# A change to a kernel

A Trainium2 kernel in raw Bass for eight cores. Each change is traced through the code before it is run; then its result is given, and at the end why.

## The inputs

From the reference program:

~~~python
kernel_name = 'mk_adj_resnorm_d2_adj_r2_c2de1d'
~~~

The reference program's inputs, by name, type and shape, before any split over the cores:

~~~text
x: float32 [128, 64, 512]
adj: float32 [64, 64]
L0_gnn_W_lang: float32 [512, 512]
L0_gnn_W_grav: float32 [512, 512]
L0_gnn_W_V: float32 [512, 512]
L0_gnn_W_O: float32 [512, 512]
L0_gnn_gate_logit: float32 []
L0_gnn_log_sigma: float32 []
L1_gnn_bias: float32 [512]
~~~

## The kernel

This version passes the check below. Parts that the changes do not touch are left out, as marked.

~~~python
from contextlib import ExitStack
import concourse.bass as bass
from concourse import mybir
CORES = 8
GRAPHS, NODES, DIM = 128, 64, 512
PART = 128
TOKENS = GRAPHS * NODES // CORES
BLOCK = 512
NB = TOKENS // BLOCK
TPB = BLOCK // PART
TILES = TOKENS // PART
DC = DIM // PART
SQUARE = 32
QUADRANTS = PART // SQUARE
WARM_UP = 8
SMALL_COLS = 2 * NODES + 2
EPS = 1e-8
LN_EPS = 1e-5
LANG, GRAV = 0, 1
Z_FILLS = 2 * DC
M_FILL = NB * Z_FILLS
Y_FILL = M_FILL + DC
OUT_ON_DVE = (7,)
OUT_ON_ACT = tuple(t for t in range(TILES) if t not in OUT_ON_DVE)
STORED_BY_ACT = (6,)
WHOLE_TILES = (6, 7)
LANG_STEPS = ("TURN_A TURN_B SUM_1 SUM_2 SUM_3 SUM_4 SUM_5 SUM_6 SUM_7 SUM WHOLE_A WHOLE DIAG SQ SQ_MAX POSITIVE TURNED "
              "ROWS COLS DEG DEG_MAX DEG_INV FACTOR SCALED").split()
GRAV_STEPS = ("TURN_A TURN_B SUM_1 SUM_2 SUM_3 SUM_4 SUM_5 SUM_6 SUM_7 SUM WHOLE_A WHOLE DIAG SQ TURNED ROWS DIST MASKED "
              "DEG DEG_MAX DEG_INV FACTOR SCALED").split()
K_STEPS = "K_SUM K_TURNED".split()
def build(nc, x, xT, w_langT, w_gravT, w_v, w_oT, small, bias, out):
    fp32, fp32r = mybir.dt.float32, mybir.dt.float32r
    ALU, ACT, AX = mybir.AluOpType, mybir.ActivationFunctionType, mybir.AxisListType
    x_blk = x.rearrange("(s t p) d -> s p t d", t=TPB, p=PART)
    out_tile = out.rearrange("(t p) d -> t p d", p=PART)
    with ExitStack() as ctx:
        def sb(name, shape, dt=fp32):
            return ctx.enter_context(nc.sbuf_tensor(name, shape, dt))
        def sem(name):
            return ctx.enter_context(nc.semaphore(name))
        stage = [sb(f"stage{n}", [PART, DC, DIM]) for n in range(4)]
        lang_raw, hT_raw0, grav_raw, hT_raw1 = stage
        v_raw, o_raw = lang_raw, hT_raw0
        x_in = [grav_raw, hT_raw1]
        o_blk = [v_raw, o_raw]
        def split_pair(name):
            return sb(f"{name}_hi", [PART, DC, DIM], fp32r), sb(f"{name}_lo", [PART, DC, DIM], fp32r)
        lang_hi, lang_lo = split_pair("lang")
        grav_hi, grav_lo = split_pair("grav")
        v_hi, v_lo = split_pair("v")
        o_hi, o_lo = split_pair("o")
        hT_split = [split_pair(f"hT{b}") for b in range(NB)]
        hT_hi, hT_lo = [p[0] for p in hT_split], [p[1] for p in hT_split]
# ... lines 55 to 63 left out
        S = [sb(f"S{w}", [PART, TPB, NODES]) for w in range(2)]
        D = [sb(f"D{w}", [PART, TPB, NODES]) for w in range(2)]
        scale_turned = [sb(f"scale_turned{w}", [PART, TPB, SQUARE]) for w in range(2)]
        scale_cols = [sb(f"scale_cols{w}", [PART, TPB, NODES]) for w in range(2)]
        K = sb("K", [PART, TPB, NODES])
        K_turned = sb("K_turned", [PART, TPB, NODES])
        KT = sb("KT", [PART, TPB, PART])
# ... lines 71 to 95 left out
        ring = [ctx.enter_context(nc.psum_tensor(f"ring{b}", [PART, BLOCK], fp32)) for b in range(4)]
        gram = [ctx.enter_context(nc.psum_tensor(f"gram{w}", [PART, TPB, 2, PART], fp32)) for w in range(2)]
        gram_bank = [gram[w][:, 2 * p:2 * p + 2, :, :].rearrange("p t l n -> p (t l n)")
                     for w in range(2) for p in range(2)]
        mix_bank = gram_bank + [ring[0][:, :], ring[1][:, :]] + gram_bank[:2]
        attend_bank = [ring[2][:, :], ring[3][:, :]]
        def fill_bank(n):
            if n in (DC, DC + 1):
                return gram_bank[2 + n - DC]
            if n >= Y_FILL:
                return ring[(n - Y_FILL) % 2][:, :]
            return ring[n % 4][:, :]
        def bank_before(n):
            earlier = [m for m in range(n) if m not in (DC, DC + 1) and m % 4 == n % 4]
            return earlier[-1]
        lang_loaded = [sem(f"lang_loaded{c}") for c in range(DC)]
        hT0_loaded = [sem(f"hT0_loaded{c}") for c in range(DC)]
        grav_loaded = [sem(f"grav_loaded{c}") for c in range(DC)]
        hT1_loaded = [sem(f"hT1_loaded{c}") for c in range(DC)]
        v_loaded = [sem(f"v_loaded{c}") for c in range(DC)]
        o_loaded = [sem(f"o_loaded{c}") for c in range(DC)]
        small_loaded = sem("small_loaded")
# ... lines 118 to 127 left out
        filled = sem("filled")
        taken_hi = sem("taken_hi")
        taken_lo = sem("taken_lo")
# ... lines 131 to 161 left out
        GRAV_HI = (2, 6, 7, 8)
        HT0_LO = (2, 5, 7, 9)
        GRAV_LO = (3, 10, 11, 12)
        NEG_C_DONE, SCALARS_DONE = 2, 4
        POOL_CONSTANTS, MASK_DONE, W1_DONE = 3, 6, 8
        def z_number(b, w, j):
            return b * Z_FILLS + w * DC + j
        def gram_number(b, w):
            return 2 * b + w
        def lang_at(b, name):
            return len(LANG_STEPS) * b + LANG_STEPS.index(name) + 1
        def grav_at(b, name):
            return len(GRAV_STEPS) * b + GRAV_STEPS.index(name) + 1
        def k_at(b, name):
            return len(K_STEPS) * b + K_STEPS.index(name) + 1
        def low_square(q, m):
            dst = KT[q * SQUARE:(q + 1) * SQUARE, :, m * SQUARE:(m + 1) * SQUARE]
            src = K_turned[m * SQUARE:(m + 1) * SQUARE, :, q % 2 * SQUARE:(q % 2 + 1) * SQUARE]
            return dst, src
        def scale_square(w, q, m):
            dst = scale_cols[w][q * SQUARE:(q + 1) * SQUARE, :, m % 2 * SQUARE:(m % 2 + 1) * SQUARE]
            return dst, scale_turned[w][m * SQUARE:(m + 1) * SQUARE, :, :]
        block = ctx.enter_context(nc.Block())
        @block.sync
        def _(sp):
            def load_first(c):
                sp.dma_start(lang_raw[:, c, :], w_langT[c * PART:(c + 1) * PART, :]).then_inc(lang_loaded[c], 16)
                sp.dma_start(hT_raw0[:, c, :], xT[0, c]).then_inc(hT0_loaded[c], 16)
            def load_grav(c):
                sp.dma_start(grav_raw[:, c, :], w_gravT[c * PART:(c + 1) * PART, :]).then_inc(grav_loaded[c], 16)
# ... lines 192 to 200 left out
            for c in range(DC):
                sp.dma_start(hT_raw1[:, c, :], xT[1, c]).then_inc(hT1_loaded[c], 16)
            sp.wait_ge(split_lo, LANG_HT0)
            for c in range(DC):
                sp.dma_start(v_raw[:, c, :], w_v[c * PART:(c + 1) * PART, :]).then_inc(v_loaded[c], 16)
                sp.dma_start(o_raw[:, c, :], w_oT[c * PART:(c + 1) * PART, :]).then_inc(o_loaded[c], 16)
            sp.wait_ge(split_lo, GRAV_SPLIT)
# ... lines 208 to 221 left out
        def _(pe):
            def three_pass(dst, terms, done):
                last = None
                for n, (a_hi, a_lo, b_hi, b_lo) in enumerate(terms):
                    pe.matmul(dst, a_hi, b_hi, start=n == 0, stop=False)
                    pe.matmul(dst, a_hi, b_lo, start=False, stop=False)
                    last = pe.matmul(dst, a_lo, b_hi, start=False, stop=n == len(terms) - 1)
                last.then_inc(done, 1)
            def z_fill(b, w, j):
                n = z_number(b, w, j)
                w_hi, w_lo = ((lang_hi, lang_lo), (grav_hi, grav_lo))[w]
                if n not in (DC, DC + 1):
                    pe.wait_ge(taken_lo, bank_before(n) + 1)
                sl = slice(j * PART, (j + 1) * PART)
                begun = n in (DC, DC + 1)
                for k in range(1 if begun else 0, DC):
                    if b == 0 and j == 0:
                        pe.wait_ge(split_lo, GRAV_LO[k])
                    if b == 1 and w == 0 and j == 0:
                        pe.wait_ge(split_lo_pool, k + 1)
                    pe.matmul(fill_bank(n), w_hi[:, k, sl], hT_hi[b][:, k, :], start=k == 0, stop=False)
                    pe.matmul(fill_bank(n), w_hi[:, k, sl], hT_lo[b][:, k, :], start=False, stop=False)
                    last = pe.matmul(fill_bank(n), w_lo[:, k, sl], hT_hi[b][:, k, :], start=False, stop=k == DC - 1)
                last.then_inc(filled, 1)
            def gram_fill(b, w):
                if b == 0 and w == GRAV:
                    pe.wait_ge(taken_lo, DC + 2)
                if b > 0 and w == LANG:
                    pe.wait_ge(lang_step, lang_at(b - 1, "WHOLE"))
                if b > 0 and w == GRAV:
                    pe.wait_ge(grav_step, grav_at(b - 1, "WHOLE"))
                for k in range(DC):
                    pe.wait_ge(taken_lo, z_number(b, w, k) + 1)
                    for t in range(TPB):
                        sl = slice(t * PART, (t + 1) * PART)
                        last = pe.matmul(gram[w][:, t, :, :], zT[:, k, w, 0, sl], zT[:, k, w, :, sl],
                                         start=k == 0 and t % 2 == 0, stop=k == DC - 1, skip_group_check=True)
                last.then_inc(gram_filled, 1)
            def m_fill(i):
                n = M_FILL + i
                pe.wait_ge(taken_lo, n - DC + 1)
                if i == 0:
                    pe.wait_ge(split_lo_pool, 3 * DC)
                sl = slice(i * PART, (i + 1) * PART)
                three_pass(fill_bank(n), [(v_hi[:, k, sl], v_lo[:, k, sl], o_hi[:, k, :], o_lo[:, k, :])
                                          for k in range(DC)], filled)
            def y_fill(t):
                n = Y_FILL + t
                if t >= 2:
                    pe.wait_ge(taken_lo, n - 1)
                b, sl = t // TPB, slice(t % TPB * PART, (t % TPB + 1) * PART)
                for c in range(DC):
                    if t == 0:
                        pe.wait_ge(taken_lo, M_FILL + max(c + 1, 2))
                    pe.matmul(fill_bank(n), hT_hi[b][:, c, sl], M_hi[:, c, :], start=c == 0, stop=False)
                    pe.matmul(fill_bank(n), hT_hi[b][:, c, sl], M_lo[:, c, :], start=False, stop=False)
                    last = pe.matmul(fill_bank(n), hT_lo[b][:, c, sl], M_hi[:, c, :], start=False, stop=c == DC - 1)
                last.then_inc(filled, 1)
            def attend(t):
# ... lines 281 to 289 left out
                pe.wait_ge(kt_lo_ready, b + 1)
                pe.wait_ge(taken_lo, Y_FILL + t + 1)
                pe.matmul(dst, KT_hi[b][:, c, :], y_hi[t], start=False, stop=False, skip_group_check=True)
                pe.matmul(dst, KT_hi[b][:, c, :], y_lo[t], start=False, stop=False, skip_group_check=True)
# ... lines 294 to 310 left out
            def first_z():
                for k in range(DC):
                    pe.wait_ge(lang_hi_ready, k + 1)
                    pe.wait_ge(split_hi, HT0_HI[k])
                    for j in range(DC):
                        sl = slice(j * PART, (j + 1) * PART)
                        pe.matmul(fill_bank(j), lang_hi[:, k, sl], hT_hi[0][:, k, :], start=k == 0, stop=False)
                    pe.wait_ge(split_lo, HT0_LO[k])
                    for j in range(DC):
                        sl = slice(j * PART, (j + 1) * PART)
                        pe.matmul(fill_bank(j), lang_hi[:, k, sl], hT_lo[0][:, k, :], start=False, stop=False)
                        last = pe.matmul(fill_bank(j), lang_lo[:, k, sl], hT_hi[0][:, k, :], start=False, stop=k == DC - 1)
                        if k == DC - 1:
                            last.then_inc(filled, 1)
                    if k == 0:
                        pe.wait_ge(split_lo, GRAV_LO[0])
                        for j in range(2):
                            bank, sl = fill_bank(z_number(0, GRAV, j)), slice(j * PART, (j + 1) * PART)
                            pe.matmul(bank, grav_hi[:, 0, sl], hT_hi[0][:, 0, :], start=True, stop=False)
                            pe.matmul(bank, grav_hi[:, 0, sl], hT_lo[0][:, 0, :], start=False, stop=False)
                            pe.matmul(bank, grav_lo[:, 0, sl], hT_hi[0][:, 0, :], start=False, stop=False)
            pe.wait_ge(pool_setup, 1)
            for n in range(WARM_UP):
                pe.matmul(ring[0][:, 0:PART], KT[:, 0, :], KT[:, 0, :], start=True, stop=True)
            first_z()
            z_fill(0, GRAV, 0)
            z_fill(0, GRAV, 1)
            gram_fill(0, LANG)
            z_fill(0, GRAV, 2)
            z_fill(0, GRAV, 3)
            z_fill(1, LANG, 0)
            gram_fill(0, GRAV)
            z_fill(1, LANG, 1)
            z_fill(1, LANG, 2)
            z_fill(1, LANG, 3)
            z_fill(1, GRAV, 0)
            gram_fill(1, LANG)
# ... lines 348 to 380 left out
        def _(act):
            def split(raw, hi, c, loaded):
                act.wait_ge(loaded, 16)
                act.activation(hi[:, c, :], raw[:, c, :], ACT.Copy).then_inc(split_hi, 1)
            def take(n, dst):
                act.wait_ge(filled, n + 1)
                act.activation(dst, fill_bank(n), ACT.Copy).then_inc(taken_hi, 1)
            def take_z(b, w, j):
                if b > 0 and j == 0:
                    act.wait_ge(gram_filled, gram_number(b - 1, w) + 1)
                take(z_number(b, w, j), zT[:, j, w, 0, :])
            def take_m(i):
                take(M_FILL + i, M_hi[:, i, :])
            def take_y(t):
                if t == 0:
                    act.wait_ge(gram_filled, 2 * NB)
                take(Y_FILL + t, o[t] if t in WHOLE_TILES else y_hi[t])
            def scale_squares(b, w):
                if w == LANG:
                    act.wait_ge(lang_step, lang_at(b, "TURNED"))
                else:
                    act.wait_ge(grav_step, grav_at(b, "TURNED"))
                for q in range(QUADRANTS):
                    dst, src = scale_square(w, q, q)
                    act.activation(dst, src, ACT.Copy).then_inc(scale_own[w], 1)
            def exponentials(b):
                if b == 0:
                    act.wait_ge(dve_setup, NEG_C_DONE)
                act.wait_ge(grav_step, grav_at(b, "DIST"))
                act.activation(S[GRAV][:, :, :], S[GRAV][:, :, :], ACT.Exp, scale=neg_c[:, 0:1]).then_inc(exp_ready, 1)
            def kt_squares(b):
                if b > 0:
                    act.wait_ge(kt_lo_ready, b)
                act.wait_ge(k_step, k_at(b, "K_TURNED"))
                for q in range(QUADRANTS):
                    dst, src = low_square(q, q)
                    act.activation(dst, src, ACT.Copy).then_inc(kt_diag, 1)
            def kt_high(b):
                act.wait_ge(kt_diag, QUADRANTS * (b + 1))
                act.wait_ge(kt_off, QUADRANTS * (b + 1))
                act.activation(KT_hi[b][:, :, :], KT[:, :, :], ACT.Copy).then_inc(kt_hi_ready, 1)
            def seed_x(t):
                if t % TPB == 0:
                    act.wait_ge(x_loaded[t // TPB], 16)
                if t < 2:
                    act.wait_ge(taken_lo, M_FILL + DC - 2 + t + 1)
                else:
                    act.wait_ge(h1_lo_ready, t - 1)
                act.activation(attend_bank[t % 2], x_tile[t], ACT.Copy).then_inc(x_seeded, 1)
            def seed_bias(t):
                if t == 0:
                    act.wait_ge(bias_loaded, 16)
                    act.wait_ge(lang_step, lang_at(1, "WHOLE"))
                elif t == 2:
                    act.wait_ge(grav_step, grav_at(1, "WHOLE"))
                elif t in (4, 5) and t + 2 not in WHOLE_TILES:
                    act.wait_ge(taken_lo, Y_FILL + t + 3)
                elif t in (4, 5):
                    act.wait_ge(taken_hi, Y_FILL + t + 3)
                elif t >= 6:
                    act.wait_ge(out_ready, OUT_ON_ACT.index(t - 6) + 1)
                act.activation(mix_bank[t], bias_b[:, :], ACT.Copy).then_inc(bias_seeded, 1)
            def h1_high(t):
                dst = o[t] if t in WHOLE_TILES else h1_hi[t]
                act.wait_ge(negated[0], t + 1)
                act.activation(dst, attend_bank[t % 2], ACT.Identity, bias=neg_m[0][:, t:t + 1])\
                    .then_inc(h1_hi_ready, 1)
            def w1_high(t):
                if t == 0:
                    act.wait_ge(pool_setup, W1_DONE)
                dst = W1_whole[:, WHOLE_TILES.index(t), :] if t in WHOLE_TILES else W1_hi[:, t, :]
                act.wait_ge(ln_step[0], t + 1)
                act.activation(dst, W1[:, :], ACT.Copy, scale=rstd[0][:, t:t + 1]).then_inc(w1_hi_ready, 1)
            def out_tile_norm(t):
                act.wait_ge(shifted, t + 1)
                act.activation(o[t], mix_bank[t], ACT.Identity, bias=shift[:, t:t + 1],
                               scale=rstd[1][:, t:t + 1]).then_inc(out_ready, 1)
            def store_tile(t):
                act.wait_ge(out_ready, OUT_ON_ACT.index(t) + 1)
                act.dma_start(out_tile[t], o[t]).then_inc(out_stored, 16)
            def gate_exponentials():
                act.wait_ge(small_loaded, 16)
                act.activation(wtmp[:, 0:1], gate_in, ACT.Exp, scale=-1.0).then_inc(exps_ready, 1)
                act.activation(wtmp[:, 1:2], sigma_in, ACT.Exp, scale=-2.0).then_inc(exps_ready, 1)
# ... lines 465 to 469 left out
            split(grav_raw, grav_hi, 1, grav_loaded[1])
            split(grav_raw, grav_hi, 2, grav_loaded[2])
            gate_exponentials()
            split(grav_raw, grav_hi, 3, grav_loaded[3])
            split(hT_raw1, hT_hi[1], 0, hT1_loaded[0])
            split(hT_raw1, hT_hi[1], 1, hT1_loaded[1])
            take_z(0, LANG, 0)
            take_z(0, LANG, 1)
            take_z(0, LANG, 2)
            take_z(0, LANG, 3)
            split(hT_raw1, hT_hi[1], 2, hT1_loaded[2])
            split(hT_raw1, hT_hi[1], 3, hT1_loaded[3])
            take_z(0, GRAV, 0)
            split(v_raw, v_hi, 0, v_loaded[0])
            split(o_raw, o_hi, 0, o_loaded[0])
            take_z(0, GRAV, 1)
            split(v_raw, v_hi, 1, v_loaded[1])
            split(o_raw, o_hi, 1, o_loaded[1])
            split(v_raw, v_hi, 2, v_loaded[2])
            split(o_raw, o_hi, 2, o_loaded[2])
            split(v_raw, v_hi, 3, v_loaded[3])
            take_z(0, GRAV, 2)
            split(o_raw, o_hi, 3, o_loaded[3])
            take_z(0, GRAV, 3)
            take_z(1, LANG, 0)
            scale_squares(0, LANG)
            take_z(1, LANG, 1)
            take_z(1, LANG, 2)
            take_z(1, LANG, 3)
            scale_squares(0, GRAV)
            exponentials(0)
            take_z(1, GRAV, 0)
            take_z(1, GRAV, 1)
            kt_squares(0)
            kt_high(0)
            take_z(1, GRAV, 2)
            take_z(1, GRAV, 3)
            take_m(0)
            seed_bias(0)
            seed_bias(1)
            take_m(1)
            take_m(2)
            seed_bias(2)
            seed_bias(3)
            seed_x(0)
            scale_squares(1, GRAV)
            take_m(3)
            scale_squares(1, LANG)
            take_y(0)
            seed_x(1)
            exponentials(1)
            take_y(1)
            h1_high(0)
            w1_high(0)
            take_y(2)
            seed_x(2)
            h1_high(1)
            take_y(3)
            w1_high(1)
            seed_x(3)
            kt_squares(1)
            kt_high(1)
            h1_high(2)
            take_y(4)
            w1_high(2)
            seed_x(4)
            h1_high(3)
            take_y(5)
            w1_high(3)
            seed_x(5)
            h1_high(4)
            w1_high(4)
            take_y(6)
            seed_x(6)
            seed_bias(4)
            out_tile_norm(0)
            h1_high(5)
            w1_high(5)
            out_tile_norm(1)
            seed_x(7)
            take_y(7)
            seed_bias(5)
            seed_bias(6)
# ... lines 553 to 564 left out
        def _(dve):
            def lang_high(c):
                dve.wait_ge(lang_loaded[c], 16)
                dve.tensor_copy(lang_hi[:, c, :], lang_raw[:, c, :]).then_inc(lang_hi_ready, 1)
            def lang_low(c):
                dve.wait_ge(lang_hi_ready, c + 1)
                dve.tensor_tensor(lang_lo[:, c, :], lang_raw[:, c, :], lang_hi[:, c, :].bitcast(fp32), ALU.subtract)\
                    .then_inc(split_lo, 1)
            def split(raw, hi, lo, c, n):
                dve.wait_ge(split_hi, n)
                dve.tensor_tensor(lo[:, c, :], raw[:, c, :], hi[:, c, :].bitcast(fp32), ALU.subtract)\
                    .then_inc(split_lo, 1)
            def take(n, hi, lo):
                dve.wait_ge(taken_hi, n + 1)
                dve.tensor_tensor(lo, fill_bank(n), hi.bitcast(fp32), ALU.subtract).then_inc(taken_lo, 1)
            def take_z(b, w, j):
                take(z_number(b, w, j), zT[:, j, w, 0, :], zT[:, j, w, 1, :])
            def take_m(i):
                take(M_FILL + i, M_hi[:, i, :], M_lo[:, i, :])
            def take_y(t):
                take(Y_FILL + t, y_hi[t], y_lo[t])
            def gate_and_width():
                dve.wait_ge(exps_ready, 2)
                dve.tensor_scalar(wtmp[:, 2:3], wtmp[:, 0:1], 1.0, None, ALU.add).then_inc(dve_setup, 1)
                dve.tensor_scalar(neg_c[:, :], wtmp[:, 1:2], -0.5, None, ALU.mult).then_inc(dve_setup, 1)
                dve.wait_ge(dve_setup, 1)
                dve.reciprocal(gain[:, 0:1], wtmp[:, 2:3]).then_inc(dve_setup, 1)
                dve.wait_ge(dve_setup, 3)
                dve.tensor_scalar(gain[:, 1:2], gain[:, 0:1], -1.0, 1.0, ALU.mult, ALU.add).then_inc(dve_setup, 1)
            eye_b = eye.unsqueeze(1).to_broadcast([PART, TPB, NODES])
            mask_t = mask[:, :].unsqueeze(1).to_broadcast([PART, TPB, NODES])
            def over_cols(v):
                return v[:, :].unsqueeze(2).to_broadcast([PART, TPB, NODES])
            step = [lang_step, grav_step]
            at = [lang_at, grav_at]
            def turn_gram(b, w):
                dve.wait_ge(gram_filled, gram_number(b, w) + 1)
                for g in range(2):
                    rows = slice(g * NODES, (g + 1) * NODES)
                    dve.transpose(turned[w][rows, :, :], gram[w][rows, :, 1, rows]).then_inc(step[w], 1)
            def sum_gram(b, w):
                dve.wait_ge(step[w], at[w](b, "TURN_B"))
                for q in range(QUADRANTS):
                    g, rows = q // 2, slice(q * SQUARE, (q + 1) * SQUARE)
                    for c in range(2):
                        mirror = slice((2 * g + c) * SQUARE, (2 * g + c + 1) * SQUARE)
                        cols, turned_cols = slice(c * SQUARE, (c + 1) * SQUARE), slice(
                            q % 2 * SQUARE, (q % 2 + 1) * SQUARE)
                        dve.tensor_tensor(S[w][rows, :, cols], gram[w][rows, :, 0, mirror],
                                          turned[w][mirror, :, turned_cols], ALU.add).then_inc(step[w], 1)
            def whole_gram(b, w):
                dve.wait_ge(step[w], at[w](b, "SUM"))
                for g in range(2):
                    rows = slice(g * NODES, (g + 1) * NODES)
                    dve.tensor_tensor(S[w][rows, :, :], gram[w][rows, :, 1, rows], S[w][rows, :, :], ALU.add)\
                        .then_inc(step[w], 1)
            def diagonal(b, w):
                if b == 0:
                    dve.wait_ge(small_loaded, 16)
                dve.wait_ge(step[w], at[w](b, "WHOLE"))
                dve.tensor_tensor(D[w][:, :, :], S[w][:, :, :], eye_b, ALU.mult).then_inc(step[w], 1)
            def squares(b, w):
                dve.wait_ge(step[w], at[w](b, "DIAG"))
                dve.reduce_sum(scale[w][:, :], D[w][:, :, :], AX.X).then_inc(step[w], 1)
            def turn_scale(b, w):
                dve.transpose(scale_turned[w][:, :, :], scale[w][:, :].unsqueeze(2).to_broadcast([PART, TPB, SQUARE]))\
                    .then_inc(step[w], 1)
            def column_factors(b, w):
                dve.wait_ge(step[w], at[w](b, "TURNED"))
                for q in range(QUADRANTS):
                    dst, src = scale_square(w, q, q ^ 1)
                    dve.tensor_copy(dst, src).then_inc(scale_off[w], 1)
            def columns_ready(b, w):
                dve.wait_ge(scale_off[w], QUADRANTS * (b + 1))
                dve.wait_ge(scale_own[w], QUADRANTS * (b + 1))
            def lang_squares_max(b):
                dve.wait_ge(lang_step, lang_at(b, "SQ"))
                dve.tensor_scalar(sq_max[:, :], scale[LANG][:, :], EPS * EPS, None, ALU.max).then_inc(lang_step, 1)
            def lang_positive(b):
                if b == 0:
                    dve.wait_ge(pool_setup, MASK_DONE)
                dve.wait_ge(lang_step, lang_at(b, "DIAG"))
                dve.scalar_tensor_tensor(S[LANG][:, :, :], S[LANG][:, :, :], 0.0, mask_t, ALU.max, ALU.mult)\
                    .then_inc(lang_step, 1)
            def lang_turn_norms(b):
                dve.wait_ge(rnorm_ready, b + 1)
                turn_scale(b, LANG)
            def lang_rows(b):
                dve.wait_ge(lang_step, lang_at(b, "POSITIVE"))
                dve.tensor_tensor(S[LANG][:, :, :], S[LANG][:, :, :], over_cols(scale[LANG]), ALU.mult)\
                    .then_inc(lang_step, 1)
            def lang_cols(b):
                columns_ready(b, LANG)
                dve.wait_ge(lang_step, lang_at(b, "ROWS"))
                dve.tensor_tensor(S[LANG][:, :, :], S[LANG][:, :, :], scale_cols[LANG][:, :, :], ALU.mult)\
                    .then_inc(lang_step, 1)
            def grav_turn_squares(b):
                dve.wait_ge(grav_step, grav_at(b, "SQ"))
                turn_scale(b, GRAV)
            def grav_rows(b):
                dve.scalar_tensor_tensor(S[GRAV][:, :, :], S[GRAV][:, :, :], -2.0, over_cols(scale[GRAV]),
                                         ALU.mult, ALU.add).then_inc(grav_step, 1)
            def grav_distance(b):
                columns_ready(b, GRAV)
                dve.wait_ge(grav_step, grav_at(b, "ROWS"))
                dve.tensor_tensor(S[GRAV][:, :, :], scale_cols[GRAV][:, :, :], S[GRAV][:, :, :], ALU.add)\
                    .then_inc(grav_step, 1)
            def grav_masked(b):
                dve.wait_ge(exp_ready, b + 1)
                dve.scalar_tensor_tensor(S[GRAV][:, :, :], S[GRAV][:, :, :], 1.0, mask_t, ALU.min, ALU.mult)\
                    .then_inc(grav_step, 1)
            def degrees(b, w):
                dve.wait_ge(step[w], at[w](b, ("COLS", "MASKED")[w]))
                dve.reduce_sum(deg[w][:, :], S[w][:, :, :], AX.X).then_inc(step[w], 1)
            def degrees_max(b, w):
                dve.wait_ge(step[w], at[w](b, "DEG"))
                dve.tensor_scalar(deg[w][:, :], deg[w][:, :], EPS, None, ALU.max).then_inc(step[w], 1)
            def degrees_inverse(b, w):
                dve.wait_ge(step[w], at[w](b, "DEG_MAX"))
                dve.reciprocal(deg[w][:, :], deg[w][:, :]).then_inc(step[w], 1)
            def row_factors(b, w):
                if b == 0:
                    dve.wait_ge(dve_setup, SCALARS_DONE)
                dve.wait_ge(step[w], at[w](b, "DEG_INV"))
                dve.tensor_scalar(deg[w][:, :], deg[w][:, :], gain[:, w:w + 1], None, ALU.mult).then_inc(step[w], 1)
            def scale_kernel(b, w):
                dve.wait_ge(step[w], at[w](b, "FACTOR"))
                dve.tensor_tensor(S[w][:, :, :], S[w][:, :, :], over_cols(deg[w]), ALU.mult).then_inc(step[w], 1)
            def sum_kernels(b):
                dve.wait_ge(lang_step, lang_at(b, "SCALED"))
                dve.wait_ge(grav_step, grav_at(b, "SCALED"))
                dve.tensor_tensor(K[:, :, :], S[LANG][:, :, :], S[GRAV][:, :, :], ALU.add).then_inc(k_step, 1)
            def turn_weights(b):
                dve.wait_ge(k_step, k_at(b, "K_SUM"))
                if b > 0:
                    dve.wait_ge(kt_diag, QUADRANTS * b)
                dve.transpose(K_turned[:, :, :], K[:, :, :]).then_inc(k_step, 1)
            def kt_squares(b):
                if b > 0:
                    dve.wait_ge(kt_hi_ready, b)
                dve.wait_ge(k_step, k_at(b, "K_TURNED"))
                for q in range(QUADRANTS):
                    dst, src = low_square(q, q ^ 1)
                    dve.tensor_copy(dst, src).then_inc(kt_off, 1)
            def kt_low(b):
                dve.wait_ge(kt_hi_ready, b + 1)
                dve.tensor_tensor(KT_lo[b][:, :, :], KT[:, :, :], KT_hi[b][:, :, :].bitcast(fp32), ALU.subtract)\
                    .then_inc(kt_lo_ready, 1)
            def residual_sums(t):
                dve.wait_ge(attend_filled, t + 1)
                dve.bn_stats(st[0][:, t, :], attend_bank[t % 2]).then_inc(sums[0], 1)
            def mix_sums(t):
                dve.wait_ge(mix_filled, t + 1)
                dve.bn_stats(st[1][:, t, :], mix_bank[t]).then_inc(sums[1], 1)
            def mean_variance(n, t):
                dve.wait_ge(sums[n], t + 1)
                dve.bn_aggr(mv[n][:, t, :], st[n][:, t, :]).then_inc(moments[n], 1)
            def negate_mean(n, t):
                dve.wait_ge(moments[n], t + 1)
                dve.tensor_scalar(neg_m[n][:, t:t + 1], mv[n][:, t, 0:1], -1.0, None, ALU.mult)\
                    .then_inc(negated[n], 1)
            def guard_variance(n, t):
                dve.wait_ge(moments[n], t + 1)
                dve.tensor_scalar(var_e[n][:, t:t + 1], mv[n][:, t, 1:2], LN_EPS, None, ALU.add)\
                    .then_inc(guarded[n], 1)
            def h1_low(t):
                dve.wait_ge(h1_hi_ready, t + 1)
                dve.scalar_tensor_tensor(h1_lo[t], attend_bank[t % 2], neg_m[0][:, t:t + 1], h1_hi[t].bitcast(fp32),
                                         ALU.add, ALU.subtract).then_inc(h1_lo_ready, 1)
            def w1_low(t):
                dve.wait_ge(w1_hi_ready, t + 1)
                dve.scalar_tensor_tensor(W1_lo[:, t, :], W1[:, :], rstd[0][:, t:t + 1], W1_hi[:, t, :].bitcast(fp32),
                                         ALU.mult, ALU.subtract).then_inc(w1_lo_ready, 1)
            def out_tile_norm(t):
                dve.wait_ge(ln_step[1], t + 1)
                dve.tensor_scalar(o[t], mix_bank[t], mv[1][:, t, 0:1], rstd[1][:, t:t + 1],
                                  ALU.subtract, ALU.mult).then_inc(out_ready_dve, 1)
# ... lines 742 to 758 left out
            take_z(0, LANG, 0)
            take_z(0, LANG, 1)
            take_z(0, LANG, 2)
            take_z(0, LANG, 3)
            take_z(0, GRAV, 0)
            take_z(0, GRAV, 1)
            turn_gram(0, LANG)
            sum_gram(0, LANG)
            take_z(0, GRAV, 2)
            whole_gram(0, LANG)
            diagonal(0, LANG)
            squares(0, LANG)
            take_z(0, GRAV, 3)
            lang_squares_max(0)
            lang_positive(0)
            take_z(1, LANG, 0)
            lang_turn_norms(0)
            column_factors(0, LANG)
            turn_gram(0, GRAV)
            sum_gram(0, GRAV)
            take_z(1, LANG, 1)
            whole_gram(0, GRAV)
            take_z(1, LANG, 2)
            diagonal(0, GRAV)
            squares(0, GRAV)
            grav_turn_squares(0)
            column_factors(0, GRAV)
            take_z(1, LANG, 3)
            grav_rows(0)
            grav_distance(0)
            lang_rows(0)
            lang_cols(0)
            grav_masked(0)
            take_z(1, GRAV, 0)
            degrees(0, LANG)
            degrees(0, GRAV)
            degrees_max(0, LANG)
            degrees_max(0, GRAV)
            degrees_inverse(0, LANG)
            degrees_inverse(0, GRAV)
            row_factors(0, LANG)
            row_factors(0, GRAV)
            scale_kernel(0, LANG)
            scale_kernel(0, GRAV)
            sum_kernels(0)
            turn_weights(0)
            kt_squares(0)
            take_z(1, GRAV, 1)
            turn_gram(1, LANG)
            kt_low(0)
            take_z(1, GRAV, 2)
            sum_gram(1, LANG)
            take_z(1, GRAV, 3)
            whole_gram(1, LANG)
            diagonal(1, LANG)
            take_m(0)
            squares(1, LANG)
            turn_gram(1, GRAV)
            sum_gram(1, GRAV)
            take_m(1)
            whole_gram(1, GRAV)
            diagonal(1, GRAV)
            lang_squares_max(1)
            squares(1, GRAV)
            take_m(2)
            grav_turn_squares(1)
            column_factors(1, GRAV)
            grav_rows(1)
            lang_positive(1)
            lang_turn_norms(1)
            grav_distance(1)
            take_m(3)
            column_factors(1, LANG)
            lang_rows(1)
            take_y(0)
            lang_cols(1)
            grav_masked(1)
            degrees(1, LANG)
            degrees(1, GRAV)
            degrees_max(1, LANG)
            degrees_max(1, GRAV)
            degrees_inverse(1, LANG)
            degrees_inverse(1, GRAV)
            row_factors(1, LANG)
            take_y(1)
            residual_sums(0)
            mean_variance(0, 0)
            negate_mean(0, 0)
            guard_variance(0, 0)
            row_factors(1, GRAV)
            scale_kernel(1, LANG)
            scale_kernel(1, GRAV)
            h1_low(0)
            take_y(2)
            w1_low(0)
            residual_sums(1)
            mean_variance(0, 1)
            negate_mean(0, 1)
            guard_variance(0, 1)
            sum_kernels(1)
            turn_weights(1)
            h1_low(1)
            take_y(3)
            w1_low(1)
            residual_sums(2)
            kt_squares(1)
            mean_variance(0, 2)
            negate_mean(0, 2)
            guard_variance(0, 2)
            mix_sums(0)
            kt_low(1)
            h1_low(2)
            take_y(4)
            w1_low(2)
            residual_sums(3)
            mean_variance(0, 3)
            negate_mean(0, 3)
            guard_variance(0, 3)
            mean_variance(1, 0)
            mix_sums(1)
            h1_low(3)
# ... lines 880 to 882 left out
            mean_variance(0, 4)
            negate_mean(0, 4)
            guard_variance(0, 4)
            guard_variance(1, 0)
            negate_mean(1, 0)
            mean_variance(1, 1)
            guard_variance(1, 1)
            mix_sums(2)
            h1_low(4)
            residual_sums(5)
            mean_variance(0, 5)
            negate_mean(0, 5)
            w1_low(4)
            guard_variance(0, 5)
            negate_mean(1, 1)
            mix_sums(3)
            mean_variance(1, 2)
            guard_variance(1, 2)
            h1_low(5)
            w1_low(5)
            mean_variance(1, 3)
            negate_mean(1, 2)
            guard_variance(1, 3)
# ... lines 906 to 910 left out
            mix_sums(4)
            residual_sums(7)
            mean_variance(0, 7)
            guard_variance(0, 7)
            negate_mean(0, 7)
            mix_sums(5)
            mean_variance(1, 4)
            mix_sums(6)
            guard_variance(1, 4)
            mean_variance(1, 5)
            negate_mean(1, 4)
            guard_variance(1, 5)
            mean_variance(1, 6)
            negate_mean(1, 5)
            guard_variance(1, 6)
            negate_mean(1, 6)
            mix_sums(7)
# ... lines 928 to 931 left out
        def _(pool):
            def split(raw, hi, lo, c, n):
                pool.wait_ge(split_hi, n + 1)
                pool.tensor_tensor(lo[:, c, :], raw[:, c, :], hi[:, c, :].bitcast(fp32), ALU.subtract)\
                    .then_inc(split_lo_pool, 1)
            def masks_and_mix_weights():
                pool.wait_ge(pool_setup, POOL_CONSTANTS)
                pool.wait_ge(small_loaded, 16)
                pool.tensor_tensor(mask[:, :], adj_in, eye, ALU.mult).then_inc(pool_setup, 1)
                pool.tensor_tensor(adj2[:, :], adj_in, adj_in, ALU.mult).then_inc(pool_setup, 1)
                pool.wait_ge(pool_setup, POOL_CONSTANTS + 2)
                pool.tensor_tensor(mask[:, :], adj_in, mask[:, :], ALU.subtract).then_inc(pool_setup, 1)
                for g in range(2):
                    rows = slice(g * NODES, (g + 1) * NODES)
                    pool.wait_ge(pool_setup, POOL_CONSTANTS + 3 + g)
                    pool.tensor_tensor(W1[rows, rows], adj2[rows, :], eye[rows, :], ALU.add).then_inc(pool_setup, 1)
                pool.wait_ge(pool_setup, W1_DONE)
            def inverse_norms(b):
                pool.wait_ge(lang_step, lang_at(b, "SQ_MAX"))
                pool.tensor_tensor(scale[LANG][:, :], sq_max[:, :], minus_half[:, :], ALU.pow).then_inc(rnorm_ready, 1)
            def inverse_deviation(n, t):
                sl = slice(t, t + 1)
                pool.wait_ge(guarded[n], t + 1)
                pool.tensor_tensor(rstd[n][:, sl], var_e[n][:, sl], minus_half[:, 0:1], ALU.pow)\
                    .then_inc(ln_step[n], 1)
            def out_shift(t):
                sl = slice(t, t + 1)
                pool.wait_ge(negated[1], t + 1)
                pool.wait_ge(ln_step[1], t + 1)
                pool.tensor_tensor(shift[:, sl], neg_m[1][:, sl], rstd[1][:, sl], ALU.mult).then_inc(shifted, 1)
# ... lines 962 to 981 left out
            inverse_deviation(0, 2)
            inverse_deviation(0, 3)
            inverse_deviation(0, 4)
            inverse_deviation(1, 0)
            out_shift(0)
            inverse_deviation(1, 1)
            inverse_deviation(0, 5)
            out_shift(1)
            inverse_deviation(1, 2)
            out_shift(2)
            inverse_deviation(1, 3)
            out_shift(3)
            inverse_deviation(0, 6)
            inverse_deviation(0, 7)
            inverse_deviation(1, 4)
            inverse_deviation(1, 5)
            out_shift(4)
            inverse_deviation(1, 6)
            out_shift(5)
            out_shift(6)
            inverse_deviation(1, 7)
def kernel(x, adj, L0_gnn_W_lang, L0_gnn_W_grav, L0_gnn_W_V, L0_gnn_W_O, L0_gnn_gate_logit,
           L0_gnn_log_sigma, L1_gnn_bias):
# ... lines 1005 to 1012 left out
    shared = {
# ... lines 1014 to 1017 left out
        "small": np.concatenate([np.tile(np.eye(NODES, dtype=np.float32), (two, 1)), np.tile(np.asarray(adj), (two, 1)),
# ... lines 1019 to 1023 left out
    aps = {n: nc.dram_tensor(n, a.shape, mybir.dt.from_np(a.dtype), kind="ExternalInput").ap()
           for n, a in arrays[0].items()}
    aps["out"] = nc.dram_tensor("out", (TOKENS, DIM), mybir.dt.float32, kind="ExternalOutput").ap()
# ... lines 1027 to 1030 left out
~~~

## The check

Each version is built for the chip and then run in the instruction-level simulator with its race detector on. The run must end, and the outputs must be finite and agree with the reference within bounds. A version can fail by a data race, a semaphore race, a deadlock, NaN or inf, wrong values, a read of memory that it has not written, or a refusal by the build. The simulator fills memory that was never written with NaN and refuses most reads of bytes that still belong to an earlier tile. The race detector takes semaphore waits and drains, with what follows from them, as order. Queue order serves between TensorE's matmuls and transposes, except in the row-tile case below; on another engine it does not order a compute instruction's write after an earlier compute instruction's read, whatever the distance. It also counts as data races, when nothing orders them, two engines on one PSUM bank and 32-partition quadrant, reads included; two matmuls from different row tiles of one tiling mode into one bank and quadrant; and two Pool instructions in which different Q7 cores both read or both write the same 16 partitions, the cores being counted from each operand's start partition. A wait on an engine's compute instruction covers its earlier compute instructions. Most reads of SBUF or PSUM bytes last written under another tensor's name are refused, padding included.

## Change 1, to the kernel above

~~~diff
--- before.py
+++ after.py
@@ -100,13 +100,13 @@
         mix_bank = gram_bank + [ring[0][:, :], ring[1][:, :]] + gram_bank[:2]
         attend_bank = [ring[2][:, :], ring[3][:, :]]
         def fill_bank(n):
-            if n in (DC, DC + 1):
-                return gram_bank[2 + n - DC]
+            if DC <= n < Z_FILLS:
+                return gram_bank[n - DC]
             if n >= Y_FILL:
                 return ring[(n - Y_FILL) % 2][:, :]
             return ring[n % 4][:, :]
         def bank_before(n):
-            earlier = [m for m in range(n) if m not in (DC, DC + 1) and m % 4 == n % 4]
+            earlier = [m for m in range(n) if not DC <= m < Z_FILLS and m % 4 == n % 4]
             return earlier[-1]
         lang_loaded = [sem(f"lang_loaded{c}") for c in range(DC)]
         hT0_loaded = [sem(f"hT0_loaded{c}") for c in range(DC)]
@@ -230,10 +230,10 @@
             def z_fill(b, w, j):
                 n = z_number(b, w, j)
                 w_hi, w_lo = ((lang_hi, lang_lo), (grav_hi, grav_lo))[w]
-                if n not in (DC, DC + 1):
+                if b > 0:
                     pe.wait_ge(taken_lo, bank_before(n) + 1)
                 sl = slice(j * PART, (j + 1) * PART)
-                begun = n in (DC, DC + 1)
+                begun = b == 0
                 for k in range(1 if begun else 0, DC):
                     if b == 0 and j == 0:
                         pe.wait_ge(split_lo, GRAV_LO[k])
@@ -244,7 +244,7 @@
                     last = pe.matmul(fill_bank(n), w_lo[:, k, sl], hT_hi[b][:, k, :], start=False, stop=k == DC - 1)
                 last.then_inc(filled, 1)
             def gram_fill(b, w):
-                if b == 0 and w == GRAV:
+                if b == 0 and w == LANG:
                     pe.wait_ge(taken_lo, DC + 2)
                 if b > 0 and w == LANG:
                     pe.wait_ge(lang_step, lang_at(b - 1, "WHOLE"))
@@ -324,7 +324,7 @@
                             last.then_inc(filled, 1)
                     if k == 0:
                         pe.wait_ge(split_lo, GRAV_LO[0])
-                        for j in range(2):
+                        for j in range(DC):
                             bank, sl = fill_bank(z_number(0, GRAV, j)), slice(j * PART, (j + 1) * PART)
                             pe.matmul(bank, grav_hi[:, 0, sl], hT_hi[0][:, 0, :], start=True, stop=False)
                             pe.matmul(bank, grav_hi[:, 0, sl], hT_lo[0][:, 0, :], start=False, stop=False)
@@ -335,8 +335,8 @@
             first_z()
             z_fill(0, GRAV, 0)
             z_fill(0, GRAV, 1)
+            z_fill(0, GRAV, 2)
             gram_fill(0, LANG)
-            z_fill(0, GRAV, 2)
             z_fill(0, GRAV, 3)
             z_fill(1, LANG, 0)
             gram_fill(0, GRAV)
@@ -473,36 +473,36 @@
             split(grav_raw, grav_hi, 3, grav_loaded[3])
             split(hT_raw1, hT_hi[1], 0, hT1_loaded[0])
             split(hT_raw1, hT_hi[1], 1, hT1_loaded[1])
+            split(hT_raw1, hT_hi[1], 2, hT1_loaded[2])
+            split(hT_raw1, hT_hi[1], 3, hT1_loaded[3])
             take_z(0, LANG, 0)
             take_z(0, LANG, 1)
             take_z(0, LANG, 2)
             take_z(0, LANG, 3)
-            split(hT_raw1, hT_hi[1], 2, hT1_loaded[2])
-            split(hT_raw1, hT_hi[1], 3, hT1_loaded[3])
+            split(v_raw, v_hi, 0, v_loaded[0])
             take_z(0, GRAV, 0)
-            split(v_raw, v_hi, 0, v_loaded[0])
             split(o_raw, o_hi, 0, o_loaded[0])
+            split(v_raw, v_hi, 1, v_loaded[1])
             take_z(0, GRAV, 1)
-            split(v_raw, v_hi, 1, v_loaded[1])
             split(o_raw, o_hi, 1, o_loaded[1])
             split(v_raw, v_hi, 2, v_loaded[2])
             split(o_raw, o_hi, 2, o_loaded[2])
+            take_z(0, GRAV, 2)
             split(v_raw, v_hi, 3, v_loaded[3])
-            take_z(0, GRAV, 2)
             split(o_raw, o_hi, 3, o_loaded[3])
             take_z(0, GRAV, 3)
             take_z(1, LANG, 0)
-            scale_squares(0, LANG)
             take_z(1, LANG, 1)
             take_z(1, LANG, 2)
+            scale_squares(0, GRAV)
             take_z(1, LANG, 3)
-            scale_squares(0, GRAV)
+            scale_squares(0, LANG)
+            take_z(1, GRAV, 0)
             exponentials(0)
-            take_z(1, GRAV, 0)
             take_z(1, GRAV, 1)
             kt_squares(0)
+            take_z(1, GRAV, 2)
             kt_high(0)
-            take_z(1, GRAV, 2)
             take_z(1, GRAV, 3)
             take_m(0)
             seed_bias(0)
@@ -514,9 +514,9 @@
             seed_x(0)
             scale_squares(1, GRAV)
             take_m(3)
+            seed_x(1)
+            take_y(0)
             scale_squares(1, LANG)
-            take_y(0)
-            seed_x(1)
             exponentials(1)
             take_y(1)
             h1_high(0)
@@ -528,8 +528,8 @@
             w1_high(1)
             seed_x(3)
             kt_squares(1)
+            h1_high(2)
             kt_high(1)
-            h1_high(2)
             take_y(4)
             w1_high(2)
             seed_x(4)
@@ -538,10 +538,10 @@
             w1_high(3)
             seed_x(5)
             h1_high(4)
+            take_y(6)
             w1_high(4)
-            take_y(6)
+            seed_bias(4)
             seed_x(6)
-            seed_bias(4)
             out_tile_norm(0)
             h1_high(5)
             w1_high(5)
@@ -762,34 +762,34 @@
             take_z(0, LANG, 3)
             take_z(0, GRAV, 0)
             take_z(0, GRAV, 1)
+            take_z(0, GRAV, 2)
             turn_gram(0, LANG)
             sum_gram(0, LANG)
-            take_z(0, GRAV, 2)
+            take_z(0, GRAV, 3)
             whole_gram(0, LANG)
+            take_z(1, LANG, 0)
             diagonal(0, LANG)
-            squares(0, LANG)
-            take_z(0, GRAV, 3)
-            lang_squares_max(0)
-            lang_positive(0)
-            take_z(1, LANG, 0)
-            lang_turn_norms(0)
-            column_factors(0, LANG)
             turn_gram(0, GRAV)
             sum_gram(0, GRAV)
             take_z(1, LANG, 1)
             whole_gram(0, GRAV)
+            squares(0, LANG)
+            diagonal(0, GRAV)
             take_z(1, LANG, 2)
-            diagonal(0, GRAV)
             squares(0, GRAV)
+            lang_squares_max(0)
             grav_turn_squares(0)
             column_factors(0, GRAV)
+            grav_rows(0)
+            lang_positive(0)
             take_z(1, LANG, 3)
-            grav_rows(0)
+            lang_turn_norms(0)
             grav_distance(0)
+            column_factors(0, LANG)
             lang_rows(0)
             lang_cols(0)
+            take_z(1, GRAV, 0)
             grav_masked(0)
-            take_z(1, GRAV, 0)
             degrees(0, LANG)
             degrees(0, GRAV)
             degrees_max(0, LANG)
@@ -802,52 +802,51 @@
             scale_kernel(0, GRAV)
             sum_kernels(0)
             turn_weights(0)
+            take_z(1, GRAV, 1)
             kt_squares(0)
-            take_z(1, GRAV, 1)
             turn_gram(1, LANG)
+            take_z(1, GRAV, 2)
             kt_low(0)
-            take_z(1, GRAV, 2)
             sum_gram(1, LANG)
             take_z(1, GRAV, 3)
             whole_gram(1, LANG)
+            take_m(0)
             diagonal(1, LANG)
-            take_m(0)
-            squares(1, LANG)
             turn_gram(1, GRAV)
             sum_gram(1, GRAV)
             take_m(1)
             whole_gram(1, GRAV)
+            squares(1, LANG)
             diagonal(1, GRAV)
+            take_m(2)
+            squares(1, GRAV)
             lang_squares_max(1)
-            squares(1, GRAV)
-            take_m(2)
             grav_turn_squares(1)
             column_factors(1, GRAV)
             grav_rows(1)
             lang_positive(1)
+            take_m(3)
             lang_turn_norms(1)
             grav_distance(1)
-            take_m(3)
             column_factors(1, LANG)
+            take_y(0)
             lang_rows(1)
-            take_y(0)
             lang_cols(1)
             grav_masked(1)
             degrees(1, LANG)
             degrees(1, GRAV)
+            take_y(1)
+            residual_sums(0)
+            mean_variance(0, 0)
+            negate_mean(0, 0)
+            guard_variance(0, 0)
             degrees_max(1, LANG)
             degrees_max(1, GRAV)
             degrees_inverse(1, LANG)
             degrees_inverse(1, GRAV)
             row_factors(1, LANG)
-            take_y(1)
-            residual_sums(0)
-            mean_variance(0, 0)
-            negate_mean(0, 0)
-            guard_variance(0, 0)
             row_factors(1, GRAV)
             scale_kernel(1, LANG)
-            scale_kernel(1, GRAV)
             h1_low(0)
             take_y(2)
             w1_low(0)
@@ -855,22 +854,23 @@
             mean_variance(0, 1)
             negate_mean(0, 1)
             guard_variance(0, 1)
+            scale_kernel(1, GRAV)
             sum_kernels(1)
-            turn_weights(1)
             h1_low(1)
             take_y(3)
             w1_low(1)
             residual_sums(2)
+            turn_weights(1)
+            mean_variance(0, 2)
             kt_squares(1)
-            mean_variance(0, 2)
             negate_mean(0, 2)
             guard_variance(0, 2)
             mix_sums(0)
-            kt_low(1)
+            residual_sums(3)
             h1_low(2)
             take_y(4)
+            kt_low(1)
             w1_low(2)
-            residual_sums(3)
             mean_variance(0, 3)
             negate_mean(0, 3)
             guard_variance(0, 3)
@@ -887,6 +887,7 @@
             negate_mean(1, 0)
             mean_variance(1, 1)
             guard_variance(1, 1)
+            negate_mean(1, 1)
             mix_sums(2)
             h1_low(4)
             residual_sums(5)
@@ -894,7 +895,6 @@
             negate_mean(0, 5)
             w1_low(4)
             guard_variance(0, 5)
-            negate_mean(1, 1)
             mix_sums(3)
             mean_variance(1, 2)
             guard_variance(1, 2)
@@ -915,8 +915,8 @@
             negate_mean(0, 7)
             mix_sums(5)
             mean_variance(1, 4)
+            guard_variance(1, 4)
             mix_sums(6)
-            guard_variance(1, 4)
             mean_variance(1, 5)
             negate_mean(1, 4)
             guard_variance(1, 5)
@@ -985,8 +985,8 @@
             inverse_deviation(1, 0)
             out_shift(0)
             inverse_deviation(1, 1)
+            out_shift(1)
             inverse_deviation(0, 5)
-            out_shift(1)
             inverse_deviation(1, 2)
             out_shift(2)
             inverse_deviation(1, 3)
@@ -994,8 +994,8 @@
             inverse_deviation(0, 6)
             inverse_deviation(0, 7)
             inverse_deviation(1, 4)
+            out_shift(4)
             inverse_deviation(1, 5)
-            out_shift(4)
             inverse_deviation(1, 6)
             out_shift(5)
             out_shift(6)
~~~

### Trace

1. The hunks, in order.
 - `fill_bank` / `bank_before`: fills 4 to 7 (block 0, GRAV) move to `gram_bank[0..3]`.
 - `z_fill`: the `taken_lo` wait now applies only for `b > 0`; `begun` holds for all of block 0.
 - `gram_fill`: the wait `taken_lo, DC + 2` moves from GRAV to LANG.
 - `first_z`: the k=0 GRAV part runs for four j instead of two.
 - PE order: `z_fill(0, GRAV, 2)` goes before `gram_fill(0, LANG)`.
 - ACT order: hT1 splits, v/o splits, takes, `scale_squares`, `exponentials`, `kt_high`, `seed_x`, `seed_bias` are permuted.
 - DVE order: takes, gram, LANG, GRAV and layer-norm steps are permuted.
 - Pool order: `out_shift(1)` and `out_shift(4)` move earlier.

2. Bank numbers. `gram_bank` is built `for w in range(2) for p in range(2)`, so [0] and [1] are the two banks of `gram[0]` (LANG), and [2] and [3] those of `gram[1]` (GRAV). `[PART, TPB, 2, PART]` fp32 is 4096 bytes a partition, two banks per gram tensor. In the new code fill 4 sits in LANG bank 0, fill 5 in LANG bank 1, fill 6 in GRAV bank 0, and fill 7 in GRAV bank 1. In the old code fills 4 and 5 sat in the GRAV banks.

3. Does a ring fill overwrite anything untaken? `bank_before(8)` now skips 4 to 7 and gives 0, so z_fill(1, LANG, 0) waits for `taken_lo` 1. Ring 0 last held fill 0. Fill 11 gives 3, wait 4; fill 12 gives 8, wait 9; fill 15 gives 11, wait 12. `m_fill(0)` waits 16-4+1 = 13, covering fill 12. The ring counts agree with their occupants.

4. Are the accumulations of fills 6 and 7 begun properly? `for j in range(DC)` issues k=0 with `start=True` on all four gram banks, one group per bank, and z_fill continues from k=1 with `start=False`. The Trainium skill page on PSUM says that `first_mm` clears only the bank of its output, so the four open groups and the ring groups do not clear each other. The `filled` increments still come in order 0 to 7, as PE runs fill 4, 5, 6, gram LANG, 7. The split waits for j=0 cover the operands of the later j. This place is sound.

5. gram_fill(0, LANG) writes `gram[0][:, t, :, :]` for t=0..3, the banks of fills 4 and 5. It first meets `pe.wait_ge(taken_lo, DC + 2)`, the value 6. DVE increments `taken_lo` in fill order, so 6 means that fills 0 to 5 were subtracted; each DVE subtraction waited on `taken_hi`, so the ACT reads are over too. LANG is covered by that line.

6. gram_fill(0, GRAV) writes `gram[1]`, where fills 6 and 7 now sit. Which line holds its first matmuls until those fills have been read? The first condition is now false for `w == GRAV`, and the other two need `b > 0`. In the loop, `pe.wait_ge(taken_lo, z_number(b, w, k) + 1)` gives 5 at k=0, 6 at k=1, 7 at k=2, 8 at k=3. But already at k=0 the loop runs t=0..3: t=0 and 1 write the bank of fill 6, t=2 and 3 the bank of fill 7, with `start` true at t=0 and t=2. The strongest `taken_lo` value then known is the 6 from gram_fill(0, LANG). The required value is 8.

7. Does something earlier on PE supply the missing order? Since the LANG gram PE has run z_fill(0, GRAV, 3), which has no `taken_lo` wait as b is 0, and z_fill(1, LANG, 0). The latter waits `taken_lo` 1 and `split_lo_pool` 1 to 4. Each Pool split waits only on a `split_hi` count, and ACT now issues the four hT1 splits before `take_z(0, LANG, 0)`, so these counts need not say anything of takes 6 and 7.

8. Pool's call sequence is among the lines left out. Could an unseen Pool step in front of the hT1 splits bring the order? The printed Pool function that waits on DVE's later progress is `inverse_norms(0)`, which waits SQ_MAX. DVE now issues `lang_squares_max(0)` after `take_z(1, LANG, 2)`, which needs PE to be past z_fill(1, LANG, 0). Placed before those splits it would block PE for ever, so it cannot be a harmless source of this order.

9. The readers: ACT `act.activation(dst, fill_bank(n), ACT.Copy)` for n=6 and 7 waits `filled` 7 and 8, and DVE `dve.tensor_tensor(lo, fill_bank(n), ...)` waits `taken_hi` 7 and 8. ACT has v and o splits ahead of take 7. PE may start overwriting while either reader is still due. That is a write after read with nothing ordering it, and also TensorE and a reader on one bank and quadrant, which the Trainium skill's PSUM page calls a collision. Arriving at the k=2 and k=3 waits later is of no help, since the k=0 matmuls have already written.

10. Do the reordered engines deadlock before that? DVE needs take 6 before `turn_gram(0, LANG)`, and PE issues fill 6 before that gram. Take 7 follows `sum_gram`, with no dependence back. ACT blocks at `scale_squares(0, GRAV)` after take (1, LANG, 2); DVE reaches `grav_turn_squares(0)` before needing take (1, LANG, 3). `scale_squares(0, LANG)` follows that take on ACT, and DVE's `lang_turn_norms(0)` follows it too. `exponentials(0)` waits DIST, which precedes the take of (1, GRAV, 0) on DVE. No cycle forms.

11. Step counts: LANG still runs DIAG, SQ, SQ_MAX, POSITIVE, TURNED, ROWS, COLS, and GRAV still runs DIAG, SQ, TURNED, ROWS, DIST, MASKED, so the semaphore names keep their values.

12. Late moves: `seed_x(1)` waits `taken_lo` M_FILL+4, met by take_m(3). `seed_bias(4)` waits `taken_hi` Y_FILL+7, met by the ACT take_y(6) just before. `out_shift(1)` waits `negated[1]` 2, and `negate_mean(1, 1)` moved up. `residual_sums(3)` needs attend(3), partly left out; the printed inputs (take_y(3), h1_low(1) for `seed_x(3)`) come earlier.

13. Weighing. The one firm fault is step 6: PE overwrites the banks of fills 6 and 7 knowing only `taken_lo` 6. It exists by the dependency order whatever the actual timing, so the race detector is expected to report it before values can be compared. The forecast is a data race on the GRAV gram banks.

Verdict before the run: it fails with a data race (chance of passing: 4 in 100).

### Result

The version failed with a data race.

~~~text
PsumBankConflict: PSUM bank conflict (core 0): PE WRITE(gram1) and the earlier Activation READ(gram1) both use PSUM bank 6, partitions 0-31, and nothing orders them: the earlier instruction is Activation instruction #27 and engine PE is only synchronized with Activation instructions through #23.
Prior Instruction I-715 : ACT Activation wait:S[filled]>=7 out=[dt.float32r@zT_set+5120:[[8192, 128], [1, 512]]] in=[dt.float32@gram1_set:[[1024, 128], [1, 512]], 0, 1, 0] func=ActivationFunctionType.Copy  update:S[taken_hi]++1
Current Instruction I-260 :  PE Matmult wait:S[taken_lo]>=5 out=[dt.float32@gram1_set:[[1024, 128], [1, 256]]] in=[dt.float32r@zT_set+1024:[[8192, 128], [512, 2], [1, 128]], dt.float32r@zT_set+1024:[[8192, 128], [1, 128]]] start_tensor_calc=True stop_tensor_calc=False tile_size=(128, 128) tile_position=(0, 0) 
~~~

## Trying a fix

Step 6 of the trace found this: the message's PE wait `taken_lo` >= 5 is the k=0 wait of `gram_fill(0, GRAV)`, and the Activation read after `filled` >= 7 is the take of fill 6. The GRAV gram needs 8 before its first matmul; LANG keeps 6.

~~~diff
--- before.py
+++ after.py
@@ -245,6 +245,6 @@
                 last.then_inc(filled, 1)
             def gram_fill(b, w):
-                if b == 0 and w == LANG:
-                    pe.wait_ge(taken_lo, DC + 2)
+                if b == 0:
+                    pe.wait_ge(taken_lo, DC + 2 * (w + 1))
                 if b > 0 and w == LANG:
                     pe.wait_ge(lang_step, lang_at(b - 1, "WHOLE"))
~~~

The wait is 6 for LANG and 8 for GRAV. At 8, DVE has read fills 6 and 7, and its `taken_hi` waits cover the ACT reads. No deadlock is expected: DVE's take of fill 7 needs only fill 7 and the LANG gram, both earlier on PE. The remaining risk is a fault that the race hid in the many permuted steps, above all beside left-out PE calls; the printed counts and orders seem consistent. Chance of passing: 88 in 100.

The patched version passed the check.

The run confirms that no race is left in the simulator, and it was not run on a chip. The patch cures the fault. It holds the whole GRAV gram until take 7 is over. By the counts, at k=0 a wait for 7 before t=0 and for 8 before t=2 would also order the readers, and only the k=0 matmuls of t=0 and 1 could then go before take 7; this was not run. In the forecast "needs only fill 7 and the LANG gram" is false: that take also waits `taken_hi` 8, behind ACT's splits of `v` and `o`.

## Why change 1 failed

The rule is that two engines on one PSUM bank and quadrant need an order. It comes from the check and from the Trainium skill's PSUM page, which reports errors and wrong data for such overlaps, so a chip is exposed. Before the change `gram[1]` held fills 4 and 5, and the GRAV wait `DC + 2` covered both of their readers.

The trace in hindsight. Step 6 decided the case, and step 7 holds with it. Fill 7, in the other bank, was equally open by the loop's arithmetic, but the message does not name it; the same wait covers it.

Step 8 is false in "The printed Pool function that waits on DVE's later progress is `inverse_norms(0)`": `inverse_deviation` waits `guarded[n]` and `out_shift` waits `negated[1]`, both DVE counts. The step also reasoned about left-out Pool calls. The message settles that doubt: nothing ordered the ACT read of fill 6 before the PE write.

Step 12 is false in "the ACT take_y(6) just before": `w1_high(4)` stands between, though the wait is still met. The pass of the patched version bears out step 10 in the simulator: no deadlock forms.

To carry over. When fills move to other PSUM banks, find the next writer of each bank and recount its wait against the last reader of the new occupant, including banks the writer reaches at its first loop trip.
